# A change to a kernel

A Trainium2 kernel in raw Bass for eight cores. Each change is traced through the code before it is run; then its result is given, and at the end why.

## The inputs

The reference program's inputs, by name, type and shape, before any split over the cores:

~~~text
dense_ctx: float32 [1024, 16]
ids: int32 [1024, 39]
tbl_0: float32 [12500, 16]
tbl_1: float32 [1000, 16]
tbl_2: float32 [1250, 16]
tbl_3: float32 [12500, 16]
tbl_4: float32 [125000, 16]
tbl_5: float32 [1000, 16]
tbl_6: float32 [1000, 16]
tbl_7: float32 [12500, 16]
tbl_8: float32 [1250, 16]
tbl_9: float32 [12500, 16]
tbl_10: float32 [1000, 16]
tbl_11: float32 [12500, 16]
tbl_12: float32 [1250, 16]
tbl_13: float32 [1250, 16]
tbl_14: float32 [1000, 16]
tbl_15: float32 [1000, 16]
tbl_16: float32 [1000, 16]
tbl_17: float32 [1000, 16]
tbl_18: float32 [125000, 16]
tbl_19: float32 [12500, 16]
tbl_20: float32 [125000, 16]
tbl_21: float32 [1000, 16]
tbl_22: float32 [12500, 16]
tbl_23: float32 [12500, 16]
tbl_24: float32 [1250, 16]
tbl_25: float32 [125000, 16]
tbl_26: float32 [12500, 16]
tbl_27: float32 [125000, 16]
tbl_28: float32 [125000, 16]
tbl_29: float32 [12500, 16]
tbl_30: float32 [1250, 16]
tbl_31: float32 [125000, 16]
tbl_32: float32 [1250, 16]
tbl_33: float32 [1250, 16]
tbl_34: float32 [1000, 16]
tbl_35: float32 [1000, 16]
tbl_36: float32 [12500, 16]
tbl_37: float32 [1250, 16]
tbl_38: float32 [1000, 16]
W_top1: float32 [272, 512]
b_top1: float32 [512]
W_top2: float32 [512, 256]
b_top2: float32 [256]
W_top3: float32 [256, 1]
L0_rec_w0: float32 [1521, 128]
L0_rec_b0: float32 [128]
L0_rec_w1: float32 [4992, 128]
L0_rec_b1: float32 [128]
L0_rec_w2: float32 [4992, 128]
L0_rec_b2: float32 [128]
~~~

## The kernel

This version passes the check below.

~~~python
from contextlib import ExitStack
import concourse.bass as bass
from concourse import mybir
FIELDS, DIM, BATCH, MAPS = 39, 16, 1024, 128
CORES = 8
PART = 128
BATCH_C = BATCH // CORES
BATCH_T = PART // DIM
TILES = BATCH_C // BATCH_T
GROUP_TILES = (1, 1, 2, 3, 3, 3, 3)
GROUPS = len(GROUP_TILES)
FIRST = tuple(sum(GROUP_TILES[:g]) for g in range(GROUPS + 1))
GROUP_OF = tuple(g for g in range(GROUPS) for _ in range(GROUP_TILES[g]))
T_MAX = max(GROUP_TILES)
N_MAX = T_MAX * PART
DELTAS = FIELDS // 2 + 1
SHIFTS = 3
ROWS = SHIFTS * FIELDS
PAIR_K = -(-DELTAS // SHIFTS)
BLOCK_EXAMPLES = {1: (3, 3, 2), 2: (6, 6, 4), 3: (8, 8, 8)}
GATHER_B = tuple(BLOCK_EXAMPLES[t] for t in GROUP_TILES)
GATHER_C = tuple(max(b) for b in GATHER_B)
GATHER_0 = tuple(sum(GATHER_C[:g]) for g in range(GROUPS + 1))
GATHERS = GATHER_0[-1]
STORED = tuple(SHIFTS * c * DIM for c in GATHER_C)
GATHER_EARLY = GATHER_0[4] + 2
GATHER_TILE = (3, 3, 3, 3, 2, 3, 3, 2)
POOL_FOLDS = range(8, 13)
PAIR_FOLDS = 8
MOVED = 2
LAST = TILES - 1
WARM, WARM_PAIRS, WARM_END = 30, (1, 1, 0, 0), (1, 1)
LAST_SUMS = 6
SECOND_AT = PAIR_K * (SHIFTS - 1)
FIRST_AT = tuple(PAIR_K * r for r in range(SHIFTS))
SHIFT_COLS = SHIFTS * (FIELDS + SECOND_AT + PAIR_K - 1)
SEL_COLS = SHIFT_COLS + ROWS
STEPS_OF = {1: ((0, 2), (2, 4), (4, 7)), 2: ((0, 2), (2, 4), (4, 6), (6, 7)), 3: tuple((k, k + 1) for k in range(PAIR_K))}
STEPS = tuple(STEPS_OF[t] if g else STEPS_OF[2] for g, t in enumerate(GROUP_TILES))
STEP_0 = tuple(sum(len(s) for s in STEPS[:g]) for g in range(GROUPS + 1))
PAIR_BUFS = 4
PER = 4
CHUNKS = -(-FIELDS // PER)
BANKS = 4
ACT_CHUNKS = (0, 2, 4, 6, 8)
ACT_C = len(ACT_CHUNKS)
SUMS = 5
ACT_FIELDS = sum(min(PER, FIELDS - PER * c) for c in ACT_CHUNKS)
DVE_FIELDS = FIELDS - ACT_FIELDS
COLS = FIELDS + 1
HALF = COLS // 2
LAG = 2
HIDDEN1, HIDDEN2 = 512, 256
FOLD_C = 9
FIRST_LAYER_SLOTS = (None, None, (-2, 2, 3), (0, 2, 5), (4, 3, 5), (0, 3, 6), (0, 3, 6))
def width(c):
    return min(PER, FIELDS - PER * c)
def dve_steps(c):
    return sum(width(k) for k in range(c + 1) if k not in ACT_CHUNKS)
def sums(tile):
    return SUMS * tile - min(tile, PAIR_FOLDS)
def act_steps(c):
    return sum(1 for k in range(c + 1) if k in ACT_CHUNKS)
class Slots:
    def __init__(self, g):
        host = CHUNKS * FIRST[g - 1]
        last = CHUNKS * FIRST[g] - 1
        if g == 1:
            self.pair, self.mm = [-1, -1, 0], [2, 4, 5]
        else:
            start, step, to_mm = FIRST_LAYER_SLOTS[g]
            self.pair = [host + start + step * q for q in range(len(STEPS[g]))]
            self.mm = [at + to_mm for at in self.pair]
        self.turn = max(self.pair[-1] + 4, 4) if g == 1 else max(host + 2, self.pair[0] + 3)
        self.turned = self.turn + 1
        self.x1_high, self.x1_low = min(self.mm[-1] + 1, last), min(self.mm[-1] + 2, last)
        assert host <= self.turned and self.mm[-1] <= last and host <= self.x1_high
SLOTS = [(g, Slots(g)) for g in range(1, GROUPS)]
def wait(engine, sem, value):
    if value > 0:
        engine.wait_ge(sem, value)
def cin_kernel(nc, ids_f, table, select, dense_t, mask, fields, w0ab, b0, w1, b1, w2, b2,
               wt1, wtc, bt1, wt2, bt2, wt3, out):
    fp32, f32r, i32 = mybir.dt.float32, mybir.dt.float32r, mybir.dt.int32
    ALU, ACT = mybir.AluOpType, mybir.ActivationFunctionType
    ctx = ExitStack()
    with ctx:
        def sb(name, shape, dt=fp32):
            return ctx.enter_context(nc.sbuf_tensor(name, shape, dt))
        def pb(name, shape, dt=fp32):
            return ctx.enter_context(nc.psum_tensor(name, shape, dt))
        def sem(name):
            return ctx.enter_context(nc.semaphore(name))
        mask_sb = sb("mask_sb", [PART, BATCH_T])
        field_sel = sb("field_sel", [ROWS, FIELDS])
        w0_raw = sb("w0_raw", [ROWS, 2, PAIR_K * MAPS])
        w0_sum = sb("w0_sum", [ROWS, PAIR_K * MAPS])
        w1_hi = sb("w1_hi", [PART, FIELDS * MAPS], f32r)
        w1_lo = sb("w1_lo", [PART, FIELDS * MAPS], f32r)
        w2_sb = sb("w2_sb", [PART, FIELDS, MAPS])
        b0_col = sb("b0_col", [PART, 1])
        b1_row = sb("b1_row", [PART, MAPS])
        b2_col = sb("b2_col", [PART, 1])
        b2_16 = sb("b2_16", [PART, 1])
        wt1_sb = sb("wt1_sb", [PART, 2, HIDDEN1])
        wt1_ctx = sb("wt1_ctx", [DIM, HIDDEN1])
        wt2_sb = sb("wt2_sb", [PART, HIDDEN1 // PART, HIDDEN2])
        wt3_sb = sb("wt3_sb", [PART, HIDDEN2 // PART])
        bt1_col = sb("bt1_col", [PART, HIDDEN1 // PART])
        bt2_col = sb("bt2_col", [PART, HIDDEN2 // PART])
        dense_sb = sb("dense_sb", [DIM, BATCH_C])
        ids_sb = sb("ids_sb", [ROWS, 2, GATHERS], i32)
        idx = sb("idx", [ROWS, GATHERS], i32)
        emb = sb("emb", [ROWS, GATHERS * DIM])
        sel = sb("sel", [ROWS, SEL_COLS + SHIFTS])
        emb_first = sb("emb_first", [ROWS, MOVED, PART])
        warm = sb("warm", [PART, 512], mybir.dt.bfloat16)
        x0_dram = {g: nc.dram_tensor(f"x0_dram{g}", (2 * ROWS, STORED[g] // SHIFTS), fp32, kind="Internal").ap()
                   for g in range(MOVED, GROUPS)}
        x0_rep = [sb(f"x0_rep{h}", [ROWS, N_MAX]) for h in range(2)]
        x0_shift = [sb(f"x0_shift{h}", [ROWS, PAIR_K * max(STORED)]) for h in range(2)]
        x0_t = sb("x0_t", [PART, 2, T_MAX, COLS])
        pair = sb("pair", [ROWS, PAIR_BUFS, 512])
        x1_hi = [sb(f"x1_hi{h}", [PART, N_MAX], f32r) for h in range(2)]
        x1_lo = [sb(f"x1_lo{h}", [PART, N_MAX], f32r) for h in range(2)]
        act_part = sb("act_part", [PART, 2, ACT_FIELDS, MAPS])
        dve_part = sb("dve_part", [PART, 2, 2, MAPS])
        x2_t = sb("x2_t", [PART, 4, MAPS])
        x0_diag = sb("x0_diag", [PART, 2, T_MAX, COLS, BATCH_T])
        p_sb = sb("p_sb", [PART, COLS, BATCH_C])
        z = sb("z", [PART, BATCH_C])
        y_sb = sb("y_sb", [1, BATCH_C])
        hid1 = sb("hid1", [PART, HIDDEN1 // PART, BATCH_C])
        hid2 = sb("hid2", [PART, HIDDEN2 // PART, BATCH_C])
        w1_raw = p_sb[:, :, :].rearrange("p a b -> p (a b)")
        t_ps = pb("t_ps", [PART, BANKS, 512])
        top_ps = pb("top_ps", [PART, 512])
        x1_ps = pb("x1_ps", [PART, 512])
        p_ps = pb("p_ps", [PART, 512])
        sh_ps = pb("sh_ps", [PART, 512])
        s_ids = sem("s_ids")
        s_idx = sem("s_idx")
        s_emb = [sem(f"s_emb{g}") for g in range(GROUPS)]
        s_store = {g: sem(f"s_store{g}") for g in range(MOVED, GROUPS)}
        s_load = {g: sem(f"s_load{g}") for g in range(MOVED, GROUPS)}
        s_shift = {g: [sem(f"s_shift{g}_{h}") for h in range(2)] for g in range(MOVED, GROUPS)}
        s_sel = sem("s_sel")
        s_warm = sem("s_warm")
        s_first = [sem(f"s_first{g}") for g in range(MOVED)]
        s_moved = sem("s_moved")
        s_rep = sem("s_rep")
        s_w0 = sem("s_w0")
        s_const = sem("s_const")
        s_w1 = [sem(f"s_w1_{c}") for c in range(CHUNKS // 2)]
        s_late = sem("s_late")
        s_set = sem("s_set")
        s_w0sum = sem("s_w0sum")
        s_whi = sem("s_whi")
        s_wlo = sem("s_wlo")
        s_b2 = sem("s_b2")
        s_pair = sem("s_pair")
        s_mm0 = sem("s_mm0")
        s_xhi = sem("s_xhi")
        s_xlo = sem("s_xlo")
        s_turn = sem("s_turn")
        s_x0t = sem("s_x0t")
        s_t = sem("s_t")
        s_acc = sem("s_acc")
        s_fold = sem("s_fold")
        s_fold_pool = sem("s_fold_pool")
        s_fold_pair = sem("s_fold_pair")
        s_join = sem("s_join")
        s_act = sem("s_act")
        s_sum = sem("s_sum")
        s_x2 = sem("s_x2")
        s_diag = sem("s_diag")
        s_p = sem("s_p")
        s_pe = sem("s_pe")
        s_z2 = sem("s_z2")
        s_z = sem("s_z")
        s_last = sem("s_last")
        s_top = sem("s_top")
        s_hid_act = sem("s_hid_act")
        s_hid_dve = sem("s_hid_dve")
        s_y = sem("s_y")
        s_out = sem("s_out")
        block = ctx.enter_context(nc.Block())
        def pair_part(x, g, q):
            a, e = STEPS[g][q]
            return x[:, (STEP_0[g] + q) % PAIR_BUFS, 0:(e - a) * PART * GROUP_TILES[g]]
        def last_bank(half):
            return (p_ps[:, 0:HALF * BATCH_T], t_ps[:, BANKS - 1, 0:HALF * BATCH_T])[half]
        def moved_bank(g, q):
            if q is None:
                return top_ps[0:ROWS, 0:PART]
            a, e = STEPS[g][q]
            bank, at = ((t_ps[0:ROWS, q, :], 0) if g == 0 else (p_ps[0:ROWS, :], a) if e <= PER else
                        (sh_ps[0:ROWS, :], 0))
            return bank[:, at * PART:(at + e - a) * PART]
        def moved_count(g, q):
            before = sum(len(STEPS[h]) + 1 for h in range(g))
            return before + 2 + (q if g == 0 else max(q, 1))
        def first_columns(r):
            start = sum(GATHER_B[0][:r]) * DIM
            return slice(start, start + GATHER_B[0][r] * DIM)
        def gathered(g, r):
            return emb[:, GATHER_0[g] * DIM:GATHER_0[g] * DIM + GATHER_B[g][r] * DIM]
        def top_bank(m):
            return (top_ps[:, 0:BATCH_C], x1_ps[:, 0:BATCH_C], t_ps[:, 0, 0:BATCH_C], t_ps[:, 1, 0:BATCH_C],
                    t_ps[:, 2, 0:BATCH_C], t_ps[:, 3, 0:BATCH_C], p_ps[0:1, 0:BATCH_C])[m]
        def w1_piece(c):
            return 2 * c * PER, min(2 * (c + 1) * PER, FIELDS)
        def load_w1(engine, c):
            a, e = w1_piece(c)
            engine.dma_start(w1_raw[:, a * MAPS:e * MAPS].rearrange("p (i s) -> p i s", s=MAPS),
                             w1[:, a * MAPS:e * MAPS].rearrange("p (i s) -> p i s", s=MAPS)).then_inc(s_w1[c], 16)
        def w1_cols(c):
            return slice(c * PER * MAPS, min((c + 1) * PER, FIELDS) * MAPS)
        @block.sync
        def _(sp):
            sp.dma_start(ids_sb[:, :, :], ids_f).then_inc(s_ids, 16)
            sp.dma_start(w0_raw[:, :, :], w0ab).then_inc(s_w0, 16)
            consts = [(mask_sb[:, :], mask), (field_sel[:, :], fields),
                      (b0_col[:, :], b0.rearrange("(p a) -> p a", a=1)),
                      (b2_col[:, :], b2.rearrange("(p a) -> p a", a=1)),
                      (b1_row[:, :], b1.rearrange("(a s) -> a s", a=1).broadcast_to([PART, MAPS]))]
            for dst, src in consts:
                sp.dma_start(dst, src).then_inc(s_const, 16)
            def store(g):
                sp.wait_ge(s_emb[g], 16 * GATHER_C[g])
                n = GATHER_C[g] * DIM
                src = emb[:, GATHER_0[g] * DIM:GATHER_0[g] * DIM + n]
                for row in (0, ROWS):
                    sp.dma_start(x0_dram[g][row:row + ROWS, :], src).then_inc(s_store[g], 16)
            def load(g):
                sp.wait_ge(s_store[g], 16 * 2)
                sp.wait_ge(s_pair, STEP_0[g - 1])
                sp.wait_ge(s_turn, g - 1)
                n, row = GROUP_TILES[g] * PART, STORED[g]
                src = bass.AP(x0_dram[g].tensor, FIRST_AT[0] * row, [[row, FIELDS], [PAIR_K * row, SHIFTS], [1, n]])
                sp.dma_start(x0_rep[g % 2][:, 0:n], src).then_inc(s_load[g], 16)
                for a, e in ((0, 2), (2, PAIR_K)):
                    src = bass.AP(x0_dram[g].tensor, (SECOND_AT + a) * row,
                                  [[row, FIELDS], [0, SHIFTS], [1, (e - a) * row]])
                    sp.dma_start(x0_shift[g % 2][:, a * row:e * row], src).then_inc(s_shift[g][a > 0], 16)
            sp.wait_ge(s_w0sum, 1)
            load_w1(sp, 1)
            sp.wait_ge(s_emb[0], 16 * GATHER_C[0])
            load_w1(sp, 2)
            sp.wait_ge(s_emb[1], 16 * GATHER_C[1])
            for c in range(3, CHUNKS // 2):
                load_w1(sp, c)
            for g in range(MOVED, 5):
                store(g)
                load(g)
            late = [(w2_sb[:, :, :], w2.rearrange("p (i s) -> p i s", s=MAPS)),
                    (wt1_sb[:, :, :], wt1.rearrange("p (k m) -> p k m", m=HIDDEN1)),
                    (wt1_ctx[:, :], wtc),
                    (wt2_sb[:, :, :], wt2.rearrange("p (k m) -> p k m", m=HIDDEN2)),
                    (wt3_sb[:, :], wt3),
                    (bt1_col[:, :], bt1),
                    (bt2_col[:, :], bt2),
                    (dense_sb[:, :], dense_t)]
            for dst, src in late:
                sp.dma_start(dst, src).then_inc(s_late, 16)
            for g in range(5, GROUPS):
                store(g)
                load(g)
            sp.wait_ge(s_y, 1)
            sp.dma_start(out.rearrange("n a -> a n"), y_sb[:, :]).then_inc(s_out, 16)
            sp.wait_ge(s_out, 16)
        @block.gpsimd
        def _(pool):
            def gather(q):
                g = next(g for g in range(GROUPS) if q < GATHER_0[g + 1])
                rows = len(GATHER_B[g]) * FIELDS
                pool.indirect_dma_start(emb[0:rows, q * DIM:(q + 1) * DIM], None, table,
                                        bass.IndirectOffsetOnAxis(ap=idx[0:rows, q:q + 1], axis=0)).then_inc(s_emb[g], 16)
            def sum_parts(tile):
                u = act_part[:, tile % 2, :, :]
                def add(step, to, of, count):
                    if step:
                        pool.wait_ge(s_sum, sums(tile) + step)
                    pool.tensor_tensor(u[:, to:to + count, :], u[:, to:to + count, :], u[:, of:of + count, :],
                                       ALU.add).then_inc(s_sum, 1)
                if tile in POOL_FOLDS:
                    pool.wait_ge(s_act, ACT_C * tile + 3)
                    pool.tensor_tensor(u[:, 4:8, :], u[:, 4:8, :], u[:, 8:12, :], ALU.add).then_inc(s_fold_pool, 1)
                    pool.wait_ge(s_fold_pool, tile - POOL_FOLDS.start + 1)
                else:
                    pool.wait_ge(s_fold, tile + 1 - len([t for t in POOL_FOLDS if t < tile]))
                if tile < PAIR_FOLDS:
                    pool.wait_ge(s_fold_pair, tile + 1)
                    add(0, 4, 12, 4)
                    at = 1
                else:
                    pool.wait_ge(s_act, ACT_C * tile + 4)
                    add(0, 4, 12, 4)
                    pool.wait_ge(s_act, ACT_C * tile + 5)
                    add(1, 4, 16, 4)
                    at = 2
                add(at, 4, 6, 2)
                add(at + 1, 2, 4, 2)
                pool.wait_ge(s_join, tile + 1)
                add(at + 2, 0, 2, 2)
                pool.wait_ge(s_sum, sums(tile + 1))
                wait(pool, s_p, tile - 3)
                pool.tensor_tensor(x2_t[:, tile % 4, :], u[:, 0, :], u[:, 1, :], ALU.add).then_inc(s_x2, 1)
            pool.wait_ge(s_idx, 1)
            for q in range(GATHER_EARLY):
                gather(q)
            for tile in range(LAST):
                sum_parts(tile)
                at = GATHER_EARLY + sum(GATHER_TILE[:tile])
                for q in range(at, GATHER_EARLY + sum(GATHER_TILE[:tile + 1])):
                    gather(q)
        @block.scalar
        def _(act):
            def w1_high(c):
                act.wait_ge(s_w1[c // 2], 16)
                act.activation(w1_hi[:, w1_cols(c)], w1_raw[:, w1_cols(c)], ACT.Copy).then_inc(s_whi, 1)
            def block_out(g):
                r = SHIFTS - 1
                act.wait_ge(s_emb[g], 16 * GATHER_C[g])
                if g == 0:
                    act.wait_ge(s_sel, 16)
                act.activation(emb_first[:, g, first_columns(r)], gathered(g, r), ACT.Copy,
                               scale=sel[:, SEL_COLS + r:SEL_COLS + r + 1]).then_inc(s_first[g], 1)
            def rep_out(g):
                act.wait_ge(s_moved, moved_count(g, 0) - (1 if g == 0 else 2))
                act.activation(x0_rep[g][:, 0:PART], moved_bank(g, None), ACT.Copy).then_inc(s_rep, 1)
            def x0t_out(g):
                act.wait_ge(s_turn, g + 1)
                if g == 0:
                    act.wait_ge(s_set, 1)
                else:
                    wait(act, s_acc, DVE_FIELDS * FIRST[g - 1])
                    wait(act, s_act, ACT_C * FIRST[g - 1])
                    wait(act, s_diag, BATCH_T * (g - 1))
                t = GROUP_TILES[g]
                src = sh_ps[:, 0:t * FIELDS].rearrange("p (t r) -> p t r", t=t)
                act.activation(x0_t[:, g % 2, 0:t, 0:FIELDS], src, ACT.Copy).then_inc(s_x0t, 1)
            def diagonal(g, batch):
                if batch == 0:
                    act.wait_ge(s_x0t, g + 1)
                    if g >= 2:
                        act.wait_ge(s_p, FIRST[g - 1])
                t = GROUP_TILES[g]
                act.activation(x0_diag[:, g % 2, 0:t, :, batch], x0_t[:, g % 2, 0:t, :], ACT.Copy,
                               scale=mask_sb[:, batch:batch + 1]).then_inc(s_diag, 1)
            def x1_high(g):
                act.wait_ge(s_mm0, STEP_0[g + 1])
                if g >= 2:
                    act.wait_ge(s_t, CHUNKS * FIRST[g - 1])
                n = PART * GROUP_TILES[g]
                act.activation(x1_hi[g % 2][:, 0:n], x1_ps[:, 0:n], ACT.Identity, bias=b0_col[:, :]).then_inc(s_xhi, 1)
            def scale_chunk(tile, c):
                g = GROUP_OF[tile]
                t = tile - FIRST[g]
                act.wait_ge(s_t, CHUNKS * tile + c + 1)
                if c == ACT_CHUNKS[0]:
                    act.wait_ge(s_x0t, g + 1)
                    wait(act, s_x2, tile - 1)
                for w in range(width(c)):
                    i = PER * c + w
                    ins = act.activation(act_part[:, tile % 2, PER * ACT_CHUNKS.index(c) + w, :],
                                         t_ps[:, (CHUNKS * tile + c) % BANKS, w * MAPS:(w + 1) * MAPS],
                                         ACT.Copy, scale=x0_t[:, g % 2, t, i:i + 1])
                ins.then_inc(s_act, 1)
            def p_out(tile):
                act.wait_ge(s_p, tile + 1)
                if tile == 0:
                    act.wait_ge(s_wlo, CHUNKS)
                b = BATCH_T * tile
                act.activation(p_sb[:, :, b:b + BATCH_T],
                               p_ps[:, 0:COLS * BATCH_T].rearrange("p (i b) -> p i b", b=BATCH_T),
                               ACT.Copy).then_inc(s_pe, 1)
            def p_out_last(half):
                act.wait_ge(s_p, TILES + half)
                act.activation(p_sb[:, half * HALF:(half + 1) * HALF, BATCH_T * LAST:BATCH_C],
                               last_bank(half).rearrange("p (i b) -> p i b", b=BATCH_T), ACT.Copy).then_inc(s_pe, 1)
            def top_out(m):
                act.wait_ge(s_top, m + 1)
                if m < 4:
                    act.activation(hid1[:, m, :], top_bank(m), ACT.Relu, bias=bt1_col[:, m:m + 1]).then_inc(s_hid_act, 1)
                elif m < 6:
                    act.activation(hid2[:, m - 4, :], top_bank(m), ACT.Relu,
                                   bias=bt2_col[:, m - 4:m - 3]).then_inc(s_hid_act, 1)
                else:
                    act.activation(y_sb[:, :], top_bank(m), ACT.Copy).then_inc(s_y, 1)
            act.dma_start(sel[:, :], select).then_inc(s_sel, 16)
            load_w1(act, 0)
            block_out(0)
            w1_high(0)
            rep_out(0)
            block_out(1)
            for c in range(1, 3):
                w1_high(c)
            act.wait_ge(s_const, 16 * 5)
            x1_high(0)
            x0t_out(0)
            w1_high(3)
            rep_out(1)
            for c in range(4, 6):
                w1_high(c)
            act.activation(b2_16[:, :], b2_col[:, :], ACT.Copy, scale=float(DIM)).then_inc(s_b2, 1)
            for tile in range(TILES):
                g = GROUP_OF[tile]
                for c in range(CHUNKS):
                    at, sg = CHUNKS * tile + c, (tile - FIRST[g]) * CHUNKS + c
                    for h, slots in SLOTS:
                        if at == slots.x1_high:
                            x1_high(h)
                    if c in ACT_CHUNKS:
                        scale_chunk(tile, c)
                    if tile == 0 and 6 + 2 * c < CHUNKS:
                        w1_high(6 + 2 * c)
                        w1_high(7 + 2 * c)
                    for h, slots in SLOTS:
                        if at == slots.turned:
                            x0t_out(h)
                    if GROUP_TILES[g] == 1:
                        if sg < BATCH_T:
                            diagonal(g, sg)
                    elif sg % 2 == 1 and sg // 2 < BATCH_T:
                        diagonal(g, sg // 2)
                    if c == 4 and tile >= LAG:
                        p_out(tile - LAG)
            p_out(LAST - 1)
            act.wait_ge(s_late, 16 * 8)
            for half in range(2):
                p_out_last(half)
            act.wait_ge(s_z2, 1)
            act.wait_ge(s_b2, 1)
            act.activation(z[:, :], sh_ps[:, 0:BATCH_C], ACT.Identity, bias=b2_16[:, :]).then_inc(s_z, 1)
            for m in (0, 2, 4, 6):
                top_out(m)
        @block.tensor
        def _(pe):
            def chunk(tile, c):
                g = GROUP_OF[tile]
                t = tile - FIRST[g]
                seq = CHUNKS * tile + c
                if tile == 0:
                    pe.wait_ge(s_wlo, c + 1)
                if c == 0 and t == 0:
                    pe.wait_ge(s_xlo, g + 1)
                if seq >= BANKS:
                    back_tile, back_c = divmod(seq - BANKS, CHUNKS)
                    if back_c in ACT_CHUNKS:
                        pe.wait_ge(s_act, ACT_C * back_tile + act_steps(back_c))
                    else:
                        pe.wait_ge(s_acc, DVE_FIELDS * back_tile + dve_steps(back_c))
                cols = slice(c * PER * MAPS, (c * PER + width(c)) * MAPS)
                dst = t_ps[:, seq % BANKS, 0:width(c) * MAPS]
                hi, lo = (x[g % 2][:, t * PART:(t + 1) * PART] for x in (x1_hi, x1_lo))
                pe.matmul(dst, hi, w1_hi[:, cols], start=True, stop=False)
                pe.matmul(dst, hi, w1_lo[:, cols], start=False, stop=False)
                pe.matmul(dst, lo, w1_hi[:, cols], start=False, stop=True).then_inc(s_t, 1)
            def layer0(g, q):
                n = PART * GROUP_TILES[g]
                pe.wait_ge(s_pair, STEP_0[g] + q + 1)
                if q == 0:
                    wait(pe, s_xlo, g)
                dst = x1_ps[:, 0:n]
                a, e = STEPS[g][q]
                for k in range(a, e):
                    ins = pe.matmul(dst, w0_sum[:, k * MAPS:(k + 1) * MAPS],
                                    pair_part(pair, g, q)[:, (k - a) * n:(k - a + 1) * n],
                                    start=(k == 0), stop=(k == PAIR_K - 1))
                ins.then_inc(s_mm0, 1)
            def turn_x0(g):
                if g < MOVED:
                    pe.wait_ge(s_rep, g + 1)
                    wait(pe, s_pair, STEP_0[g + 1] if g else 0)
                else:
                    pe.wait_ge(s_load[g], 16)
                wait(pe, s_x0t, g)
                for t in range(GROUP_TILES[g]):
                    ins = pe.matmul(sh_ps[:, t * FIELDS:(t + 1) * FIELDS],
                                    x0_rep[g % 2][:, t * PART:(t + 1) * PART], field_sel[:, :],
                                    start=True, stop=True)
                ins.then_inc(s_turn, 1)
            def products(tile):
                g = GROUP_OF[tile]
                t = tile - FIRST[g]
                pe.wait_ge(s_x2, tile + 1)
                pe.wait_ge(s_diag, BATCH_T * (g + 1))
                wait(pe, s_pe, tile)
                pe.matmul(p_ps[:, 0:COLS * BATCH_T], x2_t[:, tile % 4, :],
                          x0_diag[:, g % 2, t, :, :].rearrange("p i b -> p (i b)"), start=True, stop=True).then_inc(s_p, 1)
            def products_last():
                g = GROUP_OF[LAST]
                t = LAST - FIRST[g]
                pe.wait_ge(s_diag, BATCH_T * (g + 1))
                pe.wait_ge(s_pe, LAST)
                own = (dve_part[:, LAST % 2, 0, :], dve_part[:, LAST % 2, 1, :])
                pe.wait_ge(s_acc, DVE_FIELDS * TILES)
                for half in range(2):
                    fields = x0_diag[:, g % 2, t, half * HALF:(half + 1) * HALF, :].rearrange("p i b -> p (i b)")
                    for n, part in enumerate(own):
                        pe.matmul(last_bank(half), part, fields, start=(n == 0), stop=False)
                pe.wait_ge(s_last, LAST_SUMS)
                for half in range(2):
                    fields = x0_diag[:, g % 2, t, half * HALF:(half + 1) * HALF, :].rearrange("p i b -> p (i b)")
                    pe.matmul(last_bank(half), act_part[:, LAST % 2, 4, :], fields, start=False,
                              stop=True).then_inc(s_p, 1)
            def move(g):
                if g == 0:
                    pe.wait_ge(s_sel, 16)
                pe.wait_ge(s_first[g], SHIFTS)
                wait(pe, s_x0t, g)
                for q in (None,) + tuple(range(len(STEPS[g]))):
                    dst = moved_bank(g, q)
                    starts = (SHIFT_COLS,) if q is None else tuple(SHIFTS * (SECOND_AT + k) for k in range(*STEPS[g][q]))
                    for n, at in enumerate(starts):
                        ins = pe.matmul(dst[:, n * PART:(n + 1) * PART], sel[:, at:at + ROWS], emb_first[:, g, :],
                                        start=True, stop=True)
                    ins.then_inc(s_moved, 1)
            def keep_warm(count, bank):
                for _ in range(count):
                    pe.matmul(bank, warm[:, 0:PART], warm[:, :], start=True, stop=True)
            def layer2():
                pe.wait_ge(s_pe, TILES)
                for i in range(FIELDS):
                    if i == HALF:
                        pe.wait_ge(s_pe, TILES + 1)
                    ins = pe.matmul(sh_ps[:, 0:BATCH_C], w2_sb[:, i, :], p_sb[:, i, :], start=(i == 0),
                                    stop=(i == FIELDS - 1))
                ins.then_inc(s_z2, 1)
            def top1_context(m):
                pe.matmul(top_bank(m), wt1_ctx[:, m * PART:(m + 1) * PART], dense_sb[:, :], start=True, stop=False)
            def top1_linear(m):
                pe.matmul(top_bank(m), wt1_sb[:, 0, m * PART:(m + 1) * PART], p_sb[:, FIELDS, :], start=False, stop=False)
            def top1_cross(m):
                pe.matmul(top_bank(m), wt1_sb[:, 1, m * PART:(m + 1) * PART], z[:, :], start=False,
                          stop=True).then_inc(s_top, 1)
            def hidden_done(m):
                pe.wait_ge(s_hid_act if m % 2 == 0 else s_hid_dve, m // 2 + 1)
            def top2(m):
                for k in range(4):
                    if m == 4:
                        hidden_done(k)
                    ins = pe.matmul(top_bank(m), wt2_sb[:, k, (m - 4) * PART:(m - 3) * PART], hid1[:, k, :],
                                    start=(k == 0), stop=(k == 3))
                ins.then_inc(s_top, 1)
            def top3():
                for k in range(2):
                    hidden_done(4 + k)
                    ins = pe.matmul(top_bank(6), wt3_sb[:, k:k + 1], hid2[:, k, :], start=(k == 0), stop=(k == 1))
                ins.then_inc(s_top, 1)
            pe.wait_ge(s_warm, 1)
            keep_warm(WARM, p_ps[:, :])
            move(0)
            for q in range(len(STEPS[0])):
                pe.wait_ge(s_w0sum, 1)
                keep_warm(WARM_PAIRS[q], p_ps[:, :])
                layer0(0, q)
            pe.wait_ge(s_const, 16 * 5)
            turn_x0(0)
            for tile in range(TILES):
                for c in range(CHUNKS):
                    at = CHUNKS * tile + c
                    chunk(tile, c)
                    if at == 0:
                        move(1)
                    for h, slots in SLOTS:
                        if at == slots.turn:
                            turn_x0(h)
                        for q in range(len(STEPS[h])):
                            if at == slots.mm[q]:
                                layer0(h, q)
                    if c == 2 and tile >= LAG:
                        products(tile - LAG)
            products(LAST - 1)
            pe.wait_ge(s_late, 16 * 8)
            pe.wait_ge(s_act, ACT_C * LAST + act_steps(6))
            pe.wait_ge(s_acc, DVE_FIELDS * LAST + dve_steps(7))
            for m in range(4):
                top1_context(m)
            pe.wait_ge(s_act, ACT_C * TILES)
            keep_warm(WARM_END[0], t_ps[:, 2, :])
            products_last()
            keep_warm(WARM_END[1], t_ps[:, 2, :])
            layer2()
            for m in range(4):
                top1_linear(m)
            pe.wait_ge(s_z, 1)
            for m in range(4):
                top1_cross(m)
            for m in (4, 5):
                top2(m)
            top3()
        @block.vector
        def _(dve):
            def blocks_out(g):
                dve.wait_ge(s_emb[g], 16 * GATHER_C[g])
                if g == 0:
                    dve.wait_ge(s_sel, 16)
                for r in range(SHIFTS - 1):
                    dve.tensor_scalar(emb_first[:, g, first_columns(r)], gathered(g, r),
                                      sel[:, SEL_COLS + r:SEL_COLS + r + 1], None, op0=ALU.mult).then_inc(s_first[g], 1)
            def pair_product(g, q):
                a, e = STEPS[g][q]
                n = PART * GROUP_TILES[g]
                wait(dve, s_mm0, STEP_0[g] + q + 1 - PAIR_BUFS)
                if g < MOVED:
                    dve.wait_ge(s_moved, moved_count(g, q))
                    if q == 0:
                        dve.wait_ge(s_rep, g + 1)
                    second = moved_bank(g, q).rearrange("p (k n) -> p k n", n=n)
                else:
                    if q == 0:
                        dve.wait_ge(s_load[g], 16)
                    dve.wait_ge(s_shift[g][e > 2], 16)
                    second = x0_shift[g % 2][:, a * STORED[g]:e * STORED[g]].rearrange("p (k n) -> p k n", k=e - a)[:, :, 0:n]
                first = x0_rep[g % 2][:, 0:n].rearrange("p (k n) -> p k n", k=1).broadcast_to([ROWS, e - a, n])
                dve.tensor_tensor(pair_part(pair, g, q).rearrange("p (k n) -> p k n", n=n), first, second,
                                  ALU.mult).then_inc(s_pair, 1)
            def x1_low(g):
                n = PART * GROUP_TILES[g]
                dve.wait_ge(s_xhi, g + 1)
                dve.scalar_tensor_tensor(out=x1_lo[g % 2][:, 0:n], in0=x1_ps[:, 0:n], scalar=b0_col[:, :],
                                         in1=x1_hi[g % 2][:, 0:n].bitcast(fp32), op0=ALU.add,
                                         op1=ALU.subtract).then_inc(s_xlo, 1)
            def w1_low(c):
                dve.wait_ge(s_whi, c + 1)
                cols = w1_cols(c)
                dve.tensor_tensor(w1_lo[:, cols], w1_raw[:, cols], w1_hi[:, cols].bitcast(fp32),
                                  ALU.subtract).then_inc(s_wlo, 1)
            def sum_last(step):
                u = act_part[:, LAST % 2, :, :]
                out, other, chunks = ((u[:, 5:8, :], u[:, 1:4, :], 2), (u[:, 4:8, :], u[:, 8:12, :], 3),
                                      (u[:, 4:8, :], u[:, 12:16, :], 4), (u[:, 4:8, :], u[:, 16:20, :], 5),
                                      (u[:, 4:6, :], u[:, 6:8, :], 5), (u[:, 4, :], u[:, 5, :], 5))[step]
                dve.wait_ge(s_act, ACT_C * LAST + chunks)
                wait(dve, s_last, step)
                dve.tensor_tensor(out, out, other, ALU.add).then_inc(s_last, 1)
            def top_out(m):
                dve.wait_ge(s_top, m + 1)
                out, bias = (hid1[:, m, :], bt1_col[:, m:m + 1]) if m < 4 else (hid2[:, m - 4, :], bt2_col[:, m - 4:m - 3])
                dve.tensor_scalar(out, top_bank(m), bias, 0.0, op0=ALU.add, op1=ALU.max).then_inc(s_hid_dve, 1)
            def add_chunk(tile, c):
                g = GROUP_OF[tile]
                t = tile - FIRST[g]
                dve.wait_ge(s_t, CHUNKS * tile + c + 1)
                if dve_steps(c) == width(c):
                    dve.wait_ge(s_x0t, g + 1)
                    dve.wait_ge(s_act, ACT_C * tile + 1)
                for w in range(width(c)):
                    step = dve_steps(c) - width(c) + w
                    acc = dve_part[:, tile % 2, step % 2, :]
                    src = t_ps[:, (CHUNKS * tile + c) % BANKS, w * MAPS:(w + 1) * MAPS]
                    x0 = x0_t[:, g % 2, t, PER * c + w:PER * c + w + 1]
                    if step == 0:
                        other = b1_row[:, :]
                    elif step == 1:
                        other = act_part[:, tile % 2, 0, :]
                    else:
                        other = acc
                        dve.wait_ge(s_acc, DVE_FIELDS * tile + step - 1)
                    dve.scalar_tensor_tensor(out=acc, in0=src, scalar=x0, in1=other,
                                             op0=ALU.mult, op1=ALU.add).then_inc(s_acc, 1)
            def fold(tile):
                dve.wait_ge(s_act, ACT_C * tile + 3)
                u = act_part[:, tile % 2, :, :]
                dve.tensor_tensor(u[:, 4:8, :], u[:, 4:8, :], u[:, 8:12, :], ALU.add).then_inc(s_fold, 1)
            def fold_pair(tile):
                dve.wait_ge(s_act, ACT_C * (tile + 1))
                u = act_part[:, tile % 2, :, :]
                dve.tensor_tensor(u[:, 12:16, :], u[:, 12:16, :], u[:, 16:20, :], ALU.add).then_inc(s_fold_pair, 1)
            def join(tile):
                dve.wait_ge(s_acc, DVE_FIELDS * (tile + 1))
                dve.tensor_tensor(act_part[:, tile % 2, 0, :], dve_part[:, tile % 2, 0, :],
                                  dve_part[:, tile % 2, 1, :], ALU.add).then_inc(s_join, 1)
            dve.memset(warm[:, :], 1.0).then_inc(s_warm, 1)
            dve.wait_ge(s_ids, 16)
            dve.tensor_tensor(idx[:, :], ids_sb[:, 0, :], ids_sb[:, 1, :], ALU.add).then_inc(s_idx, 1)
            dve.memset(x0_t[:, :, :, FIELDS:COLS], 1.0).then_inc(s_set, 1)
            dve.wait_ge(s_w0, 16)
            dve.tensor_tensor(w0_sum[:, :], w0_raw[:, 0, :], w0_raw[:, 1, :], ALU.add).then_inc(s_w0sum, 1)
            blocks_out(0)
            for q in range(len(STEPS[0])):
                pair_product(0, q)
            blocks_out(1)
            for c in range(2):
                w1_low(c)
            dve.wait_ge(s_const, 16 * 5)
            x1_low(0)
            w1_low(2)
            for q in range(2):
                pair_product(1, q)
            w1_low(3)
            w1_low(4)
            for tile in range(TILES):
                for c in range(CHUNKS):
                    at = CHUNKS * tile + c
                    if tile == 0 and c % 2 == 0 and 5 + c // 2 < CHUNKS:
                        w1_low(5 + c // 2)
                    for h, slots in SLOTS:
                        if at == slots.x1_low:
                            x1_low(h)
                    if c not in ACT_CHUNKS:
                        add_chunk(tile, c)
                    if tile == LAST:
                        for step in range(LAST_SUMS):
                            if c == (3, 5, 7, 9, 9, 9)[step]:
                                sum_last(step)
                    elif c == FOLD_C and tile not in POOL_FOLDS:
                        fold(tile)
                    if c == 0 and tile:
                        if tile <= PAIR_FOLDS:
                            fold_pair(tile - 1)
                        join(tile - 1)
                    for h, slots in SLOTS:
                        for q in range(len(STEPS[h])):
                            if at == slots.pair[q]:
                                pair_product(h, q)
            dve.wait_ge(s_late, 16 * 8)
            for m in (1, 3, 5):
                top_out(m)
def kernel(**inputs):
    import numpy as np
    import concourse.bacc as bacc
    from concourse.bass_utils import run_bass_kernel_spmd
    nc = bacc.Bacc("TRN2", target_bir_lowering=False, num_devices=CORES)
    shared = {}
    def dram(name, a):
        a = np.ascontiguousarray(a)
        shared[name] = a
        return nc.dram_tensor(name, a.shape, mybir.dt.from_np(a.dtype), kind="ExternalInput").ap()
    examples = np.zeros((SHIFTS, GATHERS), np.int64)
    for g in range(GROUPS):
        for c in range(GATHER_C[g]):
            start = FIRST[g] * BATCH_T
            for r, n in enumerate(GATHER_B[g]):
                examples[r, GATHER_0[g] + c] = start + min(c, n - 1)
                start += n
    examples = np.tile(examples, (FIELDS, 1))
    field_of = np.repeat(np.arange(FIELDS), SHIFTS)[:, None]
    tables = [np.asarray(inputs[f"tbl_{f}"]) for f in range(FIELDS)]
    first_row = np.cumsum([0] + [t.shape[0] for t in tables[:-1]]).astype(np.int32)
    base = np.repeat(first_row[field_of], GATHERS, axis=1)
    mask = np.repeat(np.eye(BATCH_T, dtype=np.float32), DIM, axis=0)
    w0 = np.asarray(inputs["L0_rec_w0"]).reshape(FIELDS, FIELDS, MAPS)
    w0ab = np.zeros((FIELDS, SHIFTS, 2, PAIR_K, MAPS), np.float32)
    field = np.arange(FIELDS)
    for r in range(SHIFTS):
        for k in range(PAIR_K):
            i, j, delta = (field + FIRST_AT[r]) % FIELDS, (field + SECOND_AT + k) % FIELDS, SECOND_AT + k - FIRST_AT[r]
            if delta < DELTAS:
                w0ab[:, r, 0, k] = w0[i, j]
                if delta:
                    w0ab[:, r, 1, k] = w0[j, i]
    w0ab = w0ab.reshape(ROWS, 2, PAIR_K * MAPS)
    select = np.zeros((FIELDS, SHIFTS, SEL_COLS + SHIFTS), np.float32)
    for m in range(SHIFT_COLS):
        select[m // SHIFTS % FIELDS, :, m] = 1
    for r in range(SHIFTS):
        for f in range(FIELDS):
            select[(f + FIRST_AT[r]) % FIELDS, :, SHIFT_COLS + f * SHIFTS + r] = 1
        select[:, r, SEL_COLS + r] = 1
    select = select.reshape(ROWS, SEL_COLS + SHIFTS)
    fields = np.zeros((ROWS, FIELDS), np.float32)
    fields[np.arange(FIELDS) * SHIFTS, np.arange(FIELDS)] = 1
    ids = np.asarray(inputs["ids"]).reshape(CORES, BATCH_C, FIELDS)
    dense = np.asarray(inputs["dense_ctx"]).reshape(CORES, BATCH_C, DIM)
    per_core = [{"ids_f": np.stack([ids[c][examples, field_of], base], axis=1),
                 "dense_t": np.ascontiguousarray(dense[c].T)} for c in range(CORES)]
    args = [nc.dram_tensor("ids_f", (ROWS, 2, GATHERS), mybir.dt.int32, kind="ExternalInput").ap(),
            dram("table", np.concatenate(tables, axis=0)),
            dram("select", select),
            nc.dram_tensor("dense_t", (DIM, BATCH_C), mybir.dt.float32, kind="ExternalInput").ap(),
            dram("mask", mask), dram("fields", fields), dram("w0ab", w0ab)]
    def by_row(a, of):
        return a.reshape(-1, of, a.shape[-1]).transpose(1, 0, 2).reshape(of, -1)
    for name in ("L0_rec_b0", "L0_rec_w1", "L0_rec_b1", "L0_rec_w2", "L0_rec_b2", "W_top1", "b_top1", "W_top2",
                 "b_top2", "W_top3"):
        a = np.asarray(inputs[name])
        if name in ("b_top1", "b_top2", "W_top3"):
            a = a.reshape(-1, PART).T
        if name in ("L0_rec_w1", "L0_rec_w2", "W_top2"):
            a = by_row(a, PART)
        if name == "W_top1":
            args.append(dram(name, by_row(a[0:2 * PART], PART)))
            name, a = "W_top1_context", a[2 * PART:]
        args.append(dram(name, a))
    out = nc.dram_tensor("out_0", (BATCH_C, 1), mybir.dt.float32, kind="ExternalOutput").ap()
    cin_kernel(nc, *args, out)
    r = run_bass_kernel_spmd(nc, [{**shared, **mine} for mine in per_core], core_ids=list(range(CORES)))
    return np.concatenate([r.results[c]["out_0"] for c in range(CORES)], axis=0)
~~~

## The check

Each version is built for the chip and then run in the instruction-level simulator with its race detector on. The run must end, and the outputs must be finite and agree with the reference within bounds. A version can fail by a data race, a semaphore race, a deadlock, NaN or inf, wrong values, a read of memory that it has not written, or a refusal by the build. The simulator fills memory that was never written with NaN and refuses most reads of bytes that still belong to an earlier tile. The race detector takes semaphore waits and drains, with what follows from them, as order. Queue order serves between TensorE's matmuls and transposes, except in the row-tile case below; on another engine it does not order a compute instruction's write after an earlier compute instruction's read, whatever the distance. It also counts as data races, when nothing orders them, two engines on one PSUM bank and 32-partition quadrant, reads included; two matmuls from different row tiles of one tiling mode into one bank and quadrant; and two Pool instructions in which different Q7 cores both read or both write the same 16 partitions, the cores being counted from each operand's start partition. A wait on an engine's compute instruction covers its earlier compute instructions. Most reads of SBUF or PSUM bytes last written under another tensor's name are refused, padding included.

## Change 1, to the kernel above

~~~diff
--- before.py
+++ after.py
@@ -29,7 +29,7 @@
 PAIR_FOLDS = 8
 MOVED = 2
 LAST = TILES - 1
-WARM, WARM_PAIRS, WARM_END = 30, (1, 1, 0, 0), (1, 1)
+WARM, WARM_PAIRS, WARM_END = 0, (0, 0, 0, 0), (1, 1)
 LAST_SUMS = 6
 SECOND_AT = PAIR_K * (SHIFTS - 1)
 FIRST_AT = tuple(PAIR_K * r for r in range(SHIFTS))
@@ -66,7 +66,7 @@
         host = CHUNKS * FIRST[g - 1]
         last = CHUNKS * FIRST[g] - 1
         if g == 1:
-            self.pair, self.mm = [-1, -1, 0], [2, 4, 5]
+            self.pair, self.mm = [1, 1, 2], [4, 5, 6]
         else:
             start, step, to_mm = FIRST_LAYER_SLOTS[g]
             self.pair = [host + start + step * q for q in range(len(STEPS[g]))]
@@ -220,6 +220,7 @@
         def _(sp):
             sp.dma_start(ids_sb[:, :, :], ids_f).then_inc(s_ids, 16)
             sp.dma_start(w0_raw[:, :, :], w0ab).then_inc(s_w0, 16)
+            load_w1(sp, 1)
             consts = [(mask_sb[:, :], mask), (field_sel[:, :], fields),
                       (b0_col[:, :], b0.rearrange("(p a) -> p a", a=1)),
                       (b2_col[:, :], b2.rearrange("(p a) -> p a", a=1)),
@@ -244,10 +245,8 @@
                                   [[row, FIELDS], [0, SHIFTS], [1, (e - a) * row]])
                     sp.dma_start(x0_shift[g % 2][:, a * row:e * row], src).then_inc(s_shift[g][a > 0], 16)
             sp.wait_ge(s_w0sum, 1)
-            load_w1(sp, 1)
+            load_w1(sp, 2)
             sp.wait_ge(s_emb[0], 16 * GATHER_C[0])
-            load_w1(sp, 2)
-            sp.wait_ge(s_emb[1], 16 * GATHER_C[1])
             for c in range(3, CHUNKS // 2):
                 load_w1(sp, c)
             for g in range(MOVED, 5):
@@ -390,19 +389,17 @@
                     act.activation(y_sb[:, :], top_bank(m), ACT.Copy).then_inc(s_y, 1)
             act.dma_start(sel[:, :], select).then_inc(s_sel, 16)
             load_w1(act, 0)
+            w1_high(0)
+            w1_high(1)
             block_out(0)
-            w1_high(0)
+            w1_high(2)
             rep_out(0)
-            block_out(1)
-            for c in range(1, 3):
+            for c in range(3, 6):
                 w1_high(c)
             act.wait_ge(s_const, 16 * 5)
             x1_high(0)
             x0t_out(0)
-            w1_high(3)
-            rep_out(1)
-            for c in range(4, 6):
-                w1_high(c)
+            block_out(1)
             act.activation(b2_16[:, :], b2_col[:, :], ACT.Copy, scale=float(DIM)).then_inc(s_b2, 1)
             for tile in range(TILES):
                 g = GROUP_OF[tile]
@@ -413,9 +410,10 @@
                             x1_high(h)
                     if c in ACT_CHUNKS:
                         scale_chunk(tile, c)
-                    if tile == 0 and 6 + 2 * c < CHUNKS:
-                        w1_high(6 + 2 * c)
-                        w1_high(7 + 2 * c)
+                    if tile == 0 and c < 4:
+                        w1_high(6 + c)
+                    if at == 1:
+                        rep_out(1)
                     for h, slots in SLOTS:
                         if at == slots.turned:
                             x0t_out(h)
@@ -562,7 +560,7 @@
                 for c in range(CHUNKS):
                     at = CHUNKS * tile + c
                     chunk(tile, c)
-                    if at == 0:
+                    if at == 1:
                         move(1)
                     for h, slots in SLOTS:
                         if at == slots.turn:
@@ -679,24 +677,23 @@
             dve.memset(x0_t[:, :, :, FIELDS:COLS], 1.0).then_inc(s_set, 1)
             dve.wait_ge(s_w0, 16)
             dve.tensor_tensor(w0_sum[:, :], w0_raw[:, 0, :], w0_raw[:, 1, :], ALU.add).then_inc(s_w0sum, 1)
+            w1_low(0)
             blocks_out(0)
+            w1_low(1)
             for q in range(len(STEPS[0])):
                 pair_product(0, q)
-            blocks_out(1)
-            for c in range(2):
-                w1_low(c)
+            w1_low(2)
+            w1_low(3)
             dve.wait_ge(s_const, 16 * 5)
             x1_low(0)
-            w1_low(2)
-            for q in range(2):
-                pair_product(1, q)
-            w1_low(3)
+            blocks_out(1)
             w1_low(4)
+            w1_low(5)
             for tile in range(TILES):
                 for c in range(CHUNKS):
                     at = CHUNKS * tile + c
-                    if tile == 0 and c % 2 == 0 and 5 + c // 2 < CHUNKS:
-                        w1_low(5 + c // 2)
+                    if tile == 0 and 1 <= c <= 4:
+                        w1_low(5 + c)
                     for h, slots in SLOTS:
                         if at == slots.x1_low:
                             x1_low(h)
~~~

### Trace

1. Hunks in order.
- `WARM, WARM_PAIRS` go to zero: `keep_warm` on `p_ps` vanishes before `move(0)` and inside layer 0 of group 0.
- `Slots` for g == 1: pair [1,1,2], mm [4,5,6].
- SP: `load_w1(sp, 1)` is issued before the constants, `load_w1(sp, 2)` after `s_w0sum`; the wait on `s_emb[1]` is gone.
- ACT prologue: `w1_high` 0 to 5 come early, `block_out(1)` comes after `x0t_out(0)`, and `rep_out(1)` leaves the prologue.
- ACT loop: `w1_high(6 + c)` for c < 4, `rep_out(1)` at slot 1.
- PE: `move(1)` follows chunk 1 instead of chunk 0.
- DVE: `w1_low` is spread around the group 0 work, `blocks_out(1)` comes after `x1_low(0)`, `pair_product(1, 0..1)` moves into the loop, and `w1_low(5 + c)` runs for c 1 to 4.

2. Warm-up. `keep_warm(0, ...)` loops zero times, so no instruction is emitted. Does anything read `p_ps` relying on those writes? `move(1)` writes columns 0:256 and 256:512 with `start=True`, and DVE reads only those on 117 rows. `products` writes its own columns with `start=True`. The `warm` memset and `s_warm` remain, and `WARM_END` still reads `warm` after it. Nothing is orphaned.

3. Slot arithmetic. For g = 1, host = 0 and last = 9. turn = max(2+4, 4) = 6, turned = 7, `x1_high` = min(7, 9) = 7, `x1_low` = 8. The assertion 0 <= 7, 6 <= 9, 0 <= 7 holds. `STEPS[1]` has three steps, matching three pair and mm entries. No slot is negative now, so taking the two `pair_product(1, q)` calls out of the prologue leaves each step issued exactly once.

4. `w1` loads and counts. CHUNKS is 10, so there are five pieces: 0 on ACT; 1, 2, then 3 and 4 on SP. Each has its own semaphore and one DMA. `w1_high(c)` waits `s_w1[c // 2]`. The order of `w1_high` is 0..5, then 6, 7, 8, 9 at c = 0..3: ten, ascending, so `s_whi >= c + 1` still names chunk c. `w1_low` is 0, 1, 2, 3, 4, 5, then 6..9 at c = 1..4: ten, ascending. The dropped `s_emb[1]` wait protected no bytes of `w1_raw`, whose first overwrite is `p_out(0)` behind `s_wlo >= CHUNKS`. `store(g)` keeps its own `s_emb[g]` wait.

5. Prologue cycle test. DVE's `w1_low(0)` needs `s_whi >= 1`; ACT reaches it after only its own DMA of piece 0. `w1_low(1)` needs 2, given before `block_out(0)`. ACT's `w1_high(2)` needs piece 1, which SP issues unconditionally. `rep_out(0)` needs `s_moved >= 1`; `move(0)` needs `s_first[0] >= 3`, one from ACT and two from `blocks_out(0)`, all earlier on their queues. ACT's chunks 4 and 5 need piece 2, behind `s_w0sum`, which DVE gives before `w1_low(0)`. `x1_high(0)` needs `s_mm0 >= 4`; DVE's four pair products precede its `w1_low(2)`. DVE's `w1_low(3)` needs `s_whi >= 4`, given before `x1_high(0)`. `x1_low(0)` then gets `s_xhi`. No cycle so far.

6. Could chunk 0 overwrite a moved bank? `moved_bank(0, q)` is `t_ps[0:ROWS, q]`, and `w1_low(0)` now finishes before the pair products, so `s_wlo >= 1` no longer protects it. Chunk 0 also executes `pe.wait_ge(s_xlo, g + 1)`; `x1_low(0)` follows all four `pair_product(0, q)` on DVE, and the PE's `layer0` waits `s_pair` up to 4 too. Order holds for all four banks.

7. `move(1)` after chunk 1. It waits `s_first[1] >= 3`: DVE's `blocks_out(1)` follows `x1_low(0)`, ACT's `block_out(1)` follows `x0t_out(0)`, both before the loops. Its inputs are `s_emb[1]`, gathered early by Pool. `sel` was already waited for by both engines in group 0. Chunks 0 and 1 need `s_wlo` 1 and 2, met.
The write to `top_ps` after ACT's read in `rep_out(0)`: `wait(pe, s_x0t, 1)` is incremented by ACT later than that read. The `sh_ps` write for q = 2 follows the read of `sh_ps` by `x0t_out(0)` through the same wait.

8. Loop, slots 0 to 2. ACT slot 0: `scale_chunk(0, 0)` needs `s_t >= 1`, then `w1_high(6)` needs piece 3. Slot 1: `w1_high(7)`, then `rep_out(1)` waiting moved_count(1,0) - 2 = 8 - 2 = 6, which is `move(1)`'s first increment after five from group 0.
DVE slot 1: `w1_low(6)` needs `s_whi >= 7`, given in ACT slot 0. `add_chunk(0, 1)` needs `s_t >= 2` and `s_act >= 1`; both arrive. Then pairs q = 0 and 1 wait `s_moved >= 8` and `s_rep >= 2`; PE reaches `move(1)` without needing either. Slot 2: `w1_low(7)` needs 8, given before `rep_out(1)`; pair q = 2 waits `s_moved >= 9`, the last increment. DVE reads of `p_ps` start only after both `p_ps` parts are written; the remaining PE write is to `sh_ps`, another bank.

9. Slots 3 to 8. DVE slot 3 needs `s_whi >= 9`, from ACT slot 2 after `s_t >= 3`; PE chunk 2 needs only `s_wlo >= 3`. Slot 4 needs 10, from ACT slot 3. PE chunk 4: `s_wlo >= 5` and `s_act >= 1`; then `layer0(1,0)` needs `s_pair >= 5` and `s_xlo >= 1`, the latter clearing `x1_ps` of group 0's readers. Chunk 5: `s_wlo >= 6`, prologue, and `s_acc >= 4`; `layer0(1,1)`: `s_pair >= 6`. Chunk 6: `s_wlo >= 7`, DVE slot 1; then `turn_x0(1)` needs `s_rep >= 2` and `s_pair >= 7`, so DVE's `sh_ps` read is over before it is overwritten; `layer0(1,2)` completes `s_mm0 = 7`. ACT slot 7: `x1_high(1)` needs 7, `x0t_out(1)` needs `s_turn >= 2`. DVE slot 8: `x1_low(1)`, then the group 2 pair, whose buffer wait is `s_mm0 >= 4`. Chunks 7 to 9 need `s_wlo` 8 to 10, from DVE slots 2 to 4. All advance.

10. Buffer reuse. `pair` slots for group 1 are 0, 1, 2, waiting `s_mm0` 1, 2, 3. `load(2)` rewrites `x0_rep[0]` after `s_pair >= 4` and `s_turn >= 1`; `load(3)` rewrites `x0_rep[1]` after `s_pair >= 7` and `s_turn >= 2`, both implying `rep_out(1)` is done. `products(0)` overwrites `p_ps` behind `s_x2 >= 1`, which follows `s_join` on DVE, issued at slot 10 after the pair reads. This is in line with the Trainium skill's PSUM page, which asks for guarding by bank and quadrant.

11. Later tiles keep their slots; middle trips such as group 4 use unchanged `FIRST_LAYER_SLOTS`, and the last tile is untouched. No new operand types or sizes appear.

12. Weighing: no hang, count mismatch or unordered access was found. The riskiest access is chunk 0 writing `t_ps` bank 0 after `w1_low(0)` moved ahead of the pair products; `pe.wait_ge(s_xlo, g + 1)` closes it. The forecast is that the run ends with matching values.

Verdict before the run: it passes the check (chance of passing: 92 in 100).

### Result

The version passed the check. It also gave the right result on a Trainium2 chip.

## Why change 1 passed

A near version read memory that it had not written, or went out of bounds:

~~~text
RuntimeError: Attempt to read data for sbuf tensor x0_rep1 (id: 31) accessed memory that's uninitialized
~~~

From that version to this one:

~~~diff
--- before.py
+++ after.py
@@ -67,5 +67,5 @@
         last = CHUNKS * FIRST[g] - 1
         if g == 1:
-            self.pair, self.mm = [-1, 0, 0], [4, 5, 6]
+            self.pair, self.mm = [1, 1, 2], [4, 5, 6]
         else:
             start, step, to_mm = FIRST_LAYER_SLOTS[g]
~~~

The near version breaks in the first layer of group 1. The DVE loop tests `at == slots.pair[q]` with `at` counting from 0, so a slot of -1 never fires. In the passing kernel the prologue issued those two steps itself with `pair_product(1, q)` under `for q in range(2)`; the change removes that.

With [1, 1, 2] all three steps run in the loop. Step q = 0 comes first and alone carries `dve.wait_ge(s_rep, g + 1)`, that is `s_rep` at 2, which ACT's `rep_out(1)` gives at slot 1 after writing `x0_rep[1]`. Steps 1 and 2 follow on DVE behind that wait.

The near version, [-1, 0, 0], lost q = 0 and its wait with it. At slot 0 step q = 1 waits only for `s_mm0` at 2 and `s_moved` at 8. `move(1)` can reach 8 without `rep_out(1)`, so `x0_rep[1]` may still be unwritten. The message names `x0_rep1` as uninitialized; it does not name the instruction, but `turn_x0(1)` waits for `s_rep` at 2 and group 3 waits for `s_load[3]`, so q = 1 at slot 0, ahead of q = 2 on DVE, is the first read that nothing holds for `rep_out(1)`. The rule comes from the code's slot test and the message. The pass and the chip result are reported for [1, 1, 2].

The trace in hindsight. The forecast was right. Step 3 decided it: "No slot is negative now", so each of the three steps is issued once. Step 8 supplied the other half: pairs 0 and 1 wait for `s_moved` 8 and `s_rep` 2, and PE reaches `move(1)` without needing either. Recounted: group 0 gives 5 increments of `s_moved`, group 1 four more, 9 in all, and `rep_out(1)` waits for 6. The last step ranked chunk 0's write of `t_ps` as riskiest, while the near run broke at `x0_rep1`. The result settles the prologue order of `w1_high` and `w1_low` as free of deadlock.

To carry over. When prologue calls move into a slot-driven loop, check that every slot value is one the loop counter takes, and that the step carrying the only wait on a buffer's writer is still issued before the steps that rely on it.
